# A change to a kernel

A Trainium2 kernel in Tile for eight cores. Each change is traced through the code before it is run; then its result is given, and at the end why.

## The inputs

From the reference program:

~~~python
kernel_name = 'mk_early_fusion_d1_tok_img1024_r4_a8685e'
~~~

The reference program's inputs, by name, type and shape, before any split over the cores:

~~~text
x: bfloat16 [8, 256, 64, 2]
txt: bfloat16 [8, 512, 256]
L0_tok_log_dt: bfloat16 [256]
L0_tok_inv_A_real: bfloat16 [256, 64]
L0_tok_A_imag: bfloat16 [256, 64]
L0_tok_B_ri: bfloat16 [256, 64, 2]
L0_attn_Wq: bfloat16 [256, 1024]
L0_attn_Wk: bfloat16 [256, 256]
L0_attn_Wv: bfloat16 [256, 256]
L0_attn_Wo: bfloat16 [1024, 256]
L0_ffn_Wr: bfloat16 [256, 8]
L0_ffn_br: bfloat16 [8]
L0_ffn_W1: bfloat16 [8, 256, 512]
L0_ffn_b1: bfloat16 [8, 512]
L0_ffn_W2: bfloat16 [8, 512, 256]
L0_ffn_b2: bfloat16 [8, 256]
~~~

## The kernel

This version passes the check below. Parts that the changes do not touch are left out, as marked.

~~~python
import numpy as np
import concourse.bass as bass
import concourse.tile as tile
from concourse import mybir
from concourse.libnrt import PhysicalAddress, logical_to_physical_core_id
from concourse.replica_groups import get_dma_mask_from_physical
F32 = mybir.dt.float32
I32 = mybir.dt.int32
F16 = mybir.dt.float16
BF16 = mybir.dt.bfloat16
ACT = mybir.ActivationFunctionType
ALU = mybir.AluOpType
GROUPS = [list(range(8))]
EPS = 1e-5
NTXT = 512
NTOK = 256
L = 768
def input_shard_spec():
    c = ("core_a", "core_b", "hbm")
    return {
        "x": (None, c, None, None),
        "txt": (c, None, None),
        "L0_tok_log_dt": (c,),
        "L0_tok_inv_A_real": (c, None),
        "L0_tok_A_imag": (c, None),
        "L0_tok_B_ri": (c, None, None),
    }
def rope_table():
    inv = 1.0 / 10000.0 ** (np.arange(0, 64, 2, dtype=np.float64) / 64)
    f = np.arange(L, dtype=np.float64)[None, :] * inv[:, None]
    cos, sin = np.cos(f), np.sin(f)
    c64 = np.concatenate([cos, cos], 0)
    s64 = np.concatenate([-sin, sin], 0)
    return np.stack([np.tile(t, (2, 1)) for t in (c64, s64, -s64)], 1).astype(np.float16)
NS = 15
def routing_tables():
    tri = np.triu(np.ones((128, 128)), 1).astype(np.float16)
    rows = np.zeros((128, 96), np.float32)
    rows[:, 0:4] = 128.0 * np.arange(4)
    rows[:, 4:68] = np.tril(np.ones((8, 8)), -1).reshape(-1)
    rows[:, 68:84] = np.arange(16)
    rows[0:8, 84:92] = np.eye(8)
    rows[:, 92:96] = np.arange(512).reshape(4, 128).T
    tri = np.concatenate([tri, np.tile(np.arange(128, dtype=np.float16), (128, 1))], 1)
    return tri, rows
def kernel(tc, ins, outs):
    nc = tc.nc
    out = outs[0]
    PS = bass.MemoryType.PSUM
    pe, dve, act, pool = nc.tensor, nc.vector, nc.scalar, nc.gpsimd
    cs_d = nc.inline_tensor(rope_table(), name="rope_cs")
    tri, rows = routing_tables()
    tri_d = nc.inline_tensor(tri, name="tri")
    rows_d = nc.inline_tensor(rows, name="rows")
    code_d = nc.inline_tensor(np.tile(7 - np.arange(16, dtype=np.int32) % 8, (128, 1)), name="code")
    tokens_in = nc.dram_tensor("tokens_in", [NTXT, 256], F16)
    slots_out = nc.dram_tensor("slots_out", [NS * 128, 256], F16)
    idb_d = nc.inline_tensor(np.eye(128, dtype=np.float32), name="ident_f32")
    with (
        tc.tile_pool(name="w", bufs=1) as wp,
        tc.tile_pool(name="wk", bufs=2) as wk,
        tc.tile_pool(name="pp", bufs=1) as pp,
        tc.tile_pool(name="sh", bufs=1) as sh_pool,
        tc.tile_pool(name="sh2", bufs=1) as sh2_pool,
        tc.tile_pool(name="ps_s", bufs=2, space=PS) as ps_s,
        tc.tile_pool(name="ps_o", bufs=2, space=PS) as ps_o,
        tc.tile_pool(name="ps_m", bufs=2, space=PS) as ps_m,
    ):
        act.preload_act_table_set("natural_log_exp_and_others")
        txt_sb = wp.tile([128, 4, 256], BF16, name="txt_sb")
        nc.sync.dma_start(txt_sb[:], ins["txt"][0].rearrange("(t p) d -> p t d", p=128))
        idf = wp.tile([128, 128], F32, name="idf")
        nc.scalar.dma_start(idf[:], idb_d[:])
        wqk = wp.tile([128, 2, 1280], BF16, name="wqk")
        nc.sync.dma_start(wqk[:, :, 1024:1280], ins["L0_attn_Wk"][:, :].rearrange("(k p) n -> p k n", p=128))
        wq_src = ins["L0_attn_Wq"][:, :].rearrange("(k p) (a s g d) -> p k a s g d", p=128, a=2, s=2, g=4)
        wq_dst = wqk[:, :, 0:1024].rearrange("p k (a g s d) -> p k a g s d", a=2, g=4, s=2)
        def load_wq(a):
            for s in range(2):
                for k in range(2):
                    nc.sync.dma_start(wq_dst[:, k, a, :, s, :], wq_src[:, k, a, s])
        load_wq(0)
        a32 = wp.tile([32, 2, 64], BF16, name="a32")
        b32 = wp.tile([32, 64, 2], BF16, name="b32")
        ldt = wp.tile([32, 1], BF16, name="ldt")
        nc.scalar.dma_start(ldt[:], ins["L0_tok_log_dt"][:].unsqueeze(1))
        nc.scalar.dma_start(a32[:, 0, :], ins["L0_tok_inv_A_real"][:, :])
        nc.sync.dma_start(a32[:, 1, :], ins["L0_tok_A_imag"][:, :])
        cs = wp.tile([128, 3, L], F16, name="cs")
        nc.sync.dma_start(cs[:], cs_d[:, :, :])
        nc.sync.dma_start(b32[:], ins["L0_tok_B_ri"][:, :, :])
        xs = wp.tile([128, 2, 64, 2], BF16, name="xs")
        nc.sync.dma_start(
            xs[:], ins["x"][:, :, :, :].rearrange("c h n r -> (c h) (n r)").rearrange("(t p) f -> p t f", p=128)
            .rearrange("p t (n r) -> p t n r", r=2)
        )
        wv = wp.tile([128, 2, 256], BF16, name="wv")
        nc.sync.dma_start(wv[:], ins["L0_attn_Wv"][:, :].rearrange("(k p) n -> p k n", p=128))
        load_wq(1)
        wo = wp.tile([128, 8, 256], BF16, name="wo")
        wr = wp.tile([128, 2, 8], BF16, name="wr")
        br = wp.tile([128, 8], BF16, name="br")
        b1r = wp.tile([32, 128], BF16, name="b1r")
        b2s = wp.tile([128, 256], BF16, name="b2s")
        b1s = wp.tile([128, 512], BF16, name="b1s")
        wcat = wp.tile([128, 8, 2048], BF16, name="wcat")
        w1 = wcat[:, :, 0:1024].rearrange("p e (k n) -> p e k n", k=2)
        w2 = wcat[:, :, 1024:2048].rearrange("p e (k n) -> p e k n", k=4)
        tri_sb = wp.tile([128, 256], F16, name="tri_sb")
        ones = wp.tile([128, 128], F16, name="ones16")
        rows_sb = wp.tile([128, 96], F32, name="rows_sb")
        code = wp.tile([128, 16], I32, name="code_sb")
        for m in (b1s, b2s):
            pool.memset(m[:], 0.0)
        pool.memset(ones[:], 1.0)
        def late_loads():
            nc.sync.dma_start(wo[:], ins["L0_attn_Wo"][:, :].rearrange("(k p) n -> p k n", p=128))
            nc.sync.dma_start(wr[:], ins["L0_ffn_Wr"][:, :].rearrange("(k p) n -> p k n", p=128))
            nc.sync.dma_start(br[:], ins["L0_ffn_br"][:].partition_broadcast(128))
            nc.sync.dma_start(b1r[:], ins["L0_ffn_b1"][:, :].rearrange("e (f p) -> (e f) p", p=128))
            nc.sync.dma_start(b2s[0:8, :], ins["L0_ffn_b2"][:, :])
            nc.sync.dma_start(code[:], code_d[:, :])
        def load_experts():
            for name, k, c, n in [("L0_ffn_W1", i, 512 * i, 512) for i in range(2)] + [("L0_ffn_W2", i, 1024 + 256 * i, 256) for i in range(4)]:
                nc.sync.dma_start(wcat[:, :, c:c + n], ins[name][:, k * 128:(k + 1) * 128, :].rearrange("e p n -> p e n"))
        late_loads()
        load_experts()
        nc.sync.dma_start(b1s[0:8, :], ins["L0_ffn_b1"][:, :])
        nc.sync.dma_start(tri_sb[:], tri_d[:, :])
        nc.sync.dma_start(rows_sb[:], rows_d[:, :])
        idh = wp.tile([128, 128], F16, name="idh")
        dve.tensor_copy(idh[:], idf[:])
        idb = wp.tile([128, 128], BF16, name="idb")
        dve.tensor_copy(idb[:], idf[:])
        idf_ones = wp.tile([128, 1], F32, name="ones")
        dve.memset(idf_ones[:], 1.0)
        wsw = wp.tile([128, 2, 256], BF16, name="wsw")
        for kt in range(2):
            src = wqk[:, kt, 1024:1280].rearrange("p (h s d) -> p h s d", s=2, d=32)
            dst = wsw[:, kt, :].rearrange("p (h s d) -> p h s d", s=2, d=32)
            for s in range(2):
                dve.tensor_copy(dst[:, :, s, :], src[:, :, 1 - s, :])
        eps = wp.tile([128, 1], F32, name="eps")
        dve.memset(eps[:], EPS)
        xnT = wp.tile([128, 2, L], F16, name="xnT")
        qx = [wp.tile([128, 8, 2, 256], F16, name="qx%d" % i) for i in range(2)]
        kT = wp.tile([128, 2, 2, L], F16, name="kT")
        vt = wp.tile([128, 6, 4, 65], F16, name="vt")
        dve.memset(vt[:, :, :, 64:65], 1.0)
        xtok = wp.tile([128, 2, 256], F32, name="xtok")
        def copy(eng, dst, src):
            if eng is act:
                act.activation(dst, src, ACT.Copy)
            else:
                eng.tensor_copy(dst, src)
        def resid(t):
            return xtok[:, t, :] if t < 2 else txt_sb[:, t - 2, :]
        def layer_norm(srcs, dst, tag):
            n = len(srcs)
            mv = wk.tile([128, n, 2], F32, name="mv" + tag, tag="mv" + tag)
            for i, s in enumerate(srcs):
                st = wk.tile([128, 6], F32, name="st" + tag, tag="st")
                dve.bn_stats(st[:], s)
                dve.bn_aggr(mv[:, i, :], st[:])
            r = wk.tile([128, n], F32, name="rs" + tag, tag="rs" + tag)
            act.activation(r[:], mv[:, :, 1], ACT.Ln, bias=eps[:])
            act.activation(r[:], r[:], ACT.Exp, scale=-0.5)
            nb = wk.tile([128, n], F32, name="nb" + tag, tag="nb" + tag)
            dve.scalar_tensor_tensor(nb[:], mv[:, :, 0], -1.0, r[:], op0=ALU.mult, op1=ALU.mult)
            for i, s in enumerate(srcs):
                if i % 2 == 0:
                    act.activation(dst[:, i, :], s, ACT.Identity, scale=r[:, i:i + 1], bias=nb[:, i:i + 1])
                else:
                    dve.tensor_scalar(dst[:, i, :], s, r[:, i:i + 1], nb[:, i:i + 1], op0=ALU.mult, op1=ALU.add)
        def transpose_x(xn, n, dstT, c0, eng):
            pt = ps_m.tile([128, 2, n, 128], F16, name="pt", tag="m")
            for i in range(n):
                for k in range(2):
                    pe.transpose(pt[:, k, i, :], xn[:, i, k * 128:(k + 1) * 128], idh[:])
            copy(eng, dstT[:, :, c0:c0 + 128 * n], pt[:].rearrange("p k a b -> p k (a b)"))
        def project_k(kps, c0, n):
            m = len(kps)
            sh = [128, m, n]
            t = wk.tile([128, 2, m, n], F16, name="t_rope", tag="t_rope", bufs=2)
            for v in range(2):
                ps = ps_m.tile([128, m, n], F32, name="ps_k", tag="m")
# ... lines 187 to 194 left out
        def project_q(j, blk, eng):
            c0 = (256, 512, 0)[blk]
            ps = ps_m.tile([128, 2, 256], F32, name="ps_q", tag="m")
# ... lines 198 to 201 left out
            qs = wk.tile([128, 2, 256], F16, name="qs", tag="qs")
# ... lines 203 to 209 left out
        def project_v(t, eng):
            ps = ps_m.tile([128, 256], F32, name="ps_v", tag="m")
            for k in range(2):
                pe.matmul(ps[:], xnT[:, k, t * 128:(t + 1) * 128], wv[:, k, :], start=k == 0, stop=k == 1)
            copy(eng, vt[:, t, :, 0:64], ps[:].rearrange("p (v d) -> p v d", v=4))
        def scores(j, kt, blk):
            p = pp.tile([128, 2, 2, 256], BF16, name="p", tag="p", bufs=10)
            ps = ps_s.tile([128, 2, 2, 256], F32, name="ps_s", tag="s")
            kp = j // 4
            for i in range(2):
                for s in range(2):
                    pe.matmul(ps[:, s, i, :], kT[:, kp, s, (kt + i) * 128:(kt + i + 1) * 128],
                              qx[blk % 2][:, j, s, :], start=True, stop=True)
            act.activation(p[:], ps[:], ACT.Exp, scale=0.125)
            return p
        rinv = wp.tile([128, 6, 16], F32, name="rinv")
        on_img = wp.tile([128, 2, 16, 64], F16, name="on_img")
        on_txt = wp.tile([128, 4, 16, 64], F16, name="on_txt")
        def on(t):
            return on_img[:, t:] if t < 2 else on_txt[:, t - 2:]
        part = sh2_pool.tile([128, 2, 8, 2, 2, 65], F32, name="part", offset=0)
        def weigh(j, pt):
            kp = j // 4
            po = ps_o.tile([128, 2, 2, 65], F32, name="po", tag="o")
# ... lines 234 to 243 left out
        def normalise(j, po, t0, eng):
            kp, g = divmod(j, 4)
            hv = rinv[:, t0:t0 + 2, 8 * kp:8 * kp + 8].rearrange("p t (s g) -> p s t g", g=4)[:, :, :, g]
            dve.reciprocal(hv, po[:, :, :, 64])
            ov = on(t0)[:, 0:2, 8 * kp:8 * kp + 8, :].rearrange("p t (s g) d -> p s t g d", g=4)[:, :, :, g, :]
            eng.tensor_tensor(ov, po[:, :, :, 0:64], hv.unsqueeze(3).to_broadcast([128, 2, 2, 64]), op=ALU.mult)
        h2 = wp.tile([128, 6, 256], F32, name="h2")
        def out_proj(t, eng=act):
            pt = ps_m.tile([128, 8, 128], F16, name="pt_o", tag="m")
            flat = on(t)[:, 0].rearrange("p h d -> p (h d)")
            for i in range(8):
                pe.transpose(pt[:, i, :], flat[:, i * 128:(i + 1) * 128], idh[:])
            oT = wk.tile([128, 8, 128], F16, name="oT", tag="oT")
            copy(eng, oT[:], pt[:])
            ph = ps_m.tile([128, 256], F32, name="ps_h", tag="m")
            for i in range(8):
                pe.matmul(ph[:], oT[:, i, :], wo[:, i, :], start=i == 0, stop=i == 7)
            dve.tensor_tensor(h2[:, t, :], ph[:], resid(t), op=ALU.add)
        for h in range(2):
            xn_txt = wk.tile([128, 2, 256], F16, name="xn_txt", tag="xn")
# ... lines 264 to 269 left out
        z = wk.tile([128, 2, 16], F32, name="z", bufs=1)
        s2 = wk.tile([128, 4, 16], F32, name="s2", bufs=1)
        Bs = wk.tile([128, 2, 1, 16], F32, name="Bs", bufs=1)
        C = wk.tile([128, 2, 8, 16], F16, name="C", bufs=1)
        E = wk.tile([128, 2, 4, 16], F32, name="E", bufs=1)
        BE = wk.tile([128, 2, 4, 16], F16, name="BE", bufs=1)
        W = sh_pool.tile([128, 2, 33, 16], F32, name="W", offset=0)
        T = sh_pool.tile([128, 2, 16, 16], F32, name="cT", offset=4224)
        U = sh_pool.tile([128, 2, 16, 16], F32, name="cU", offset=6272)
        snd = sh_pool.tile([128, 8, 2, 32], F32, name="snd", offset=4224)
        rcv = sh_pool.tile([128, 8, 2, 32], F32, name="rcv", offset=6272)
        Tp = sh_pool.tile([128, 2, 8, 16], F32, name="cTp", offset=20608)
        Up = sh_pool.tile([128, 2, 8, 16], F32, name="cUp", offset=21632)
        W16 = sh_pool.tile([128, 2, 16, 64], F16, name="W16", offset=8320)
        V16 = sh_pool.tile([128, 2, 33, 16], F16, name="V16", offset=22656)
        T16 = sh_pool.tile([128, 2, 32, 16], F16, name="T16", offset=12416)
        U16 = sh_pool.tile([128, 2, 32, 16], F16, name="U16", offset=14464)
        G16 = sh_pool.tile([128, 2, 4, 8, 16], F16, name="G16", offset=16512)
        def cmul(eng, dr, di, a, b, shape):
            m = shape[2]
            ar = a.to_broadcast(shape)
            t, u = (T16, U16) if a.dtype == F16 else (T, U) if eng is dve else (Tp, Up)
            t, u = t[:, :, 0:m, :], u[:, :, 0:m, :]
            eng.tensor_tensor(t, ar, b[:, 0:1].to_broadcast(shape), op=ALU.mult)
            eng.tensor_tensor(u, ar, b[:, 1:2].to_broadcast(shape), op=ALU.mult)
            eng.tensor_tensor(dr, t[:, 0], u[:, 1], op=ALU.subtract)
            eng.tensor_tensor(di, t[:, 1], u[:, 0], op=ALU.add)
        def tok_inputs():
            pr = ps_o.tile([128, 5, 16], F32, name="pr", tag="o")
# ... lines 299 to 306 left out
            pc = ps_o.tile([128, 2, 2, 64], F32, name="pc", tag="o")
# ... lines 308 to 312 left out
            prs = wk.tile([128, 5, 16], F32, name="prs", bufs=1)
# ... lines 314 to 319 left out
        def tok_mobius():
            zz = wk.tile([128, 2, 16], F32, name="zz", bufs=1)
            dve.tensor_tensor(zz[:], z[:], z[:], op=ALU.mult)
            dve.tensor_tensor(s2[:, 0, :], zz[:, 0, :], zz[:, 1, :], op=ALU.add)
            dve.tensor_scalar(s2[:, 3, :], s2[:, 0, :], -1.0, 1.0, op0=ALU.mult, op1=ALU.add)
            dve.scalar_tensor_tensor(s2[:, 1, :], z[:, 0, :], -2.0, s2[:, 0, :], op0=ALU.mult, op1=ALU.add)
            dve.tensor_scalar(s2[:, 1, :], s2[:, 1, :], 1.0, None, op0=ALU.add)
            dve.reciprocal(s2[:, 2, :], s2[:, 1, :])
            pool.memset(W[:, 0, 0, :], 1.0)
            pool.memset(W[:, 1, 0, :], 0.0)
            dve.tensor_tensor(W[:, 0, 1, :], s2[:, 3, :], s2[:, 2, :], op=ALU.mult)
            dve.scalar_tensor_tensor(W[:, 1, 1, :], z[:, 1, :], 2.0, s2[:, 2, :], op0=ALU.mult, op1=ALU.mult)
        def tok_powers(m):
            cmul(pool if m < 16 else dve, W[:, 0, m + 1:2 * m + 1, :], W[:, 1, m + 1:2 * m + 1, :],
                 W[:, :, 1:m + 1, :], W[:, :, m:m + 1, :], [128, 2, m, 16])
        def tok_late_powers():
            pool.tensor_copy(E[:, :, 0, :], W[:, :, 0, :])
            cmul(pool, E[:, 0, 1:2, :], E[:, 1, 1:2, :], W[:, :, 32:33, :], W[:, :, 32:33, :], [128, 2, 1, 16])
            cmul(pool, E[:, 0, 2:3, :], E[:, 1, 2:3, :], E[:, :, 1:2, :], E[:, :, 1:2, :], [128, 2, 1, 16])
            cmul(pool, E[:, 0, 3:4, :], E[:, 1, 3:4, :], E[:, :, 1:2, :], E[:, :, 2:3, :], [128, 2, 1, 16])
            cmul(pool, BE[:, 0], BE[:, 1], E[:], Bs[:], [128, 2, 4, 16])
            act.activation(V16[:], W[:], ACT.Copy)
            for r in range(2):
                act.activation(W16[:, r, :, 0:33].rearrange("p j a -> p a j"), W[:, r], ACT.Copy)
        def tok_table():
            d = [W16[:, r, :, 33:64].rearrange("p j a -> p a j") for r in range(2)]
            cmul(dve, d[0], d[1], V16[:, :, 1:32, :], V16[:, :, 32:33, :], [128, 2, 31, 16])
# ... lines 347 to 360 left out
        def tok_kernel(part):
            if not kps:
                kps.extend(p.tile([128, 16, 2, 8], F32, name="kps", tag=t) for p, t in ((ps_o, "o"), (ps_m, "m")))
            for j in range(4 * part, 4 * part + 4):
                for bh in range(2):
                    for r in range(2):
                        for hh in range(2):
                            h = slice(hh * 64, hh * 64 + 64)
                            rhs = G16[h, r, :, :, j].rearrange("p (k b) c -> p k b c", b=2)[:, :, bh, :]
                            pe.matmul(kps[hh][bh * 64:bh * 64 + 64, j], W16[h, r, j, :], rhs, start=r == 0, stop=r == 1)
        def tok_send():
            for hh in range(2):
                act.activation(snd[:, :, :, hh * 16:hh * 16 + 16].rearrange("p c k j -> p j k c"), kps[hh][:], ACT.Copy, scale=2.0)
            with tc.collective(replica_groups=GROUPS, shared_outs=[rcv[:]], sems=1) as cc:
                inc = cc.remote_dma_broadcast_einops(
                    rcv[:].rearrange("p c k h -> p c (k h)"), snd[:].rearrange("p c k h -> p c (k h)"),
                    remote_sem=cc.sems[0], rearrange="R P S F -> S P R F")
                cc.wait_inc(cc.sems[0], inc, acquire=[rcv[:]])
        b1T = wp.tile([128, 8, 4], F32, name="b1T")
        def ffn_setup():
            pb1 = ps_m.tile([128, 32], F32, name="pb1", tag="m")
            pe.matmul(pb1[:], b1r[:], idb[0:32, 0:32], start=True, stop=True)
            dve.tensor_copy(b1T[:].rearrange("p e f -> p (e f)"), pb1[:])
        x2T = wp.tile([128, 2, L], F16, name="x2T")
        gate = wp.tile([128, 6, 8], F32, name="gate")
        acc = h2
        def norm2(t0, nt, sparse=False):
            xn = xn2[:, t0 - 2:t0] if sparse else wk.tile([128, 2, 256], F16, name="xn2", tag="xn2", bufs=1)
            layer_norm([h2[:, t0 + i, :] for i in range(nt)], xn, "c%d" % nt)
            transpose_x(xn, nt, x2T, t0 * 128, dve)
        chosen = wp.tile([128, 2, 4, 8], F32, name="chosen")
        keep16 = wp.tile([128, 4, 8], F16, name="keep16")
        gate2 = wp.tile([128, 4, 2], F32, name="gate2")
        xn2 = wp.tile([128, 4, 256], F16, name="xn2s")
        def route(t0, nt, sparse=False):
            pl = ps_m.tile([128, 4, 8], F32, name="pl", tag="m")
            lg = wk.tile([128, 4, 8], F32, name="lg", tag="lg")
            m8 = wk.tile([128, 4, 8], F32, name="m8", tag="m8")
# ... lines 399 to 407 left out
            if sparse:
# ... lines 409 to 416 left out
                sm = wk.tile([128, 4], F32, name="sm", tag="sm")
# ... lines 418 to 421 left out
            keep = wk.tile([128, 4, 8], F32, name="keep", tag="keep")
            ex = wk.tile([128, 4, 8], F32, name="ex", tag="ex")
            dve.tensor_tensor(keep[:, 0:nt], lg[:, 0:nt], m8[:, 0:nt, 1:2].to_broadcast(sh), op=ALU.is_ge)
            dve.tensor_tensor(ex[:, 0:nt], lg[:, 0:nt], m8[:, 0:nt, 0:1].to_broadcast(sh), op=ALU.subtract)
            act.activation(ex[:, 0:nt], ex[:, 0:nt], ACT.Exp)
            dve.tensor_tensor(ex[:, 0:nt], ex[:, 0:nt], keep[:, 0:nt], op=ALU.mult)
            sm = wk.tile([128, 4], F32, name="sm", tag="sm")
            dve.reduce_sum(sm[:, 0:nt], ex[:, 0:nt], axis=mybir.AxisListType.X)
            dve.reciprocal(sm[:, 0:nt], sm[:, 0:nt])
            dve.tensor_tensor(gate[:, t0:t0 + nt, :], ex[:, 0:nt], sm[:, 0:nt].unsqueeze(2).to_broadcast(sh), op=ALU.mult)
        def bias2(t0, nt):
            g16 = wk.tile([128, 4, 8], F16, name="g16", tag="g16")
            dve.tensor_copy(g16[:, 0:nt], gate[:, t0:t0 + nt, :])
            pg = ps_m.tile([8, 4, 128], F16, name="pg", tag="m")
            for i in range(nt):
                pe.transpose(pg[:, i, :], g16[:, i, :], idh[:])
            gT = wk.tile([8, 4, 128], F16, name="gT", tag="gT", bufs=1)
            dve.tensor_copy(gT[:, 0:nt], pg[:, 0:nt])
            for i in range(0, nt, 2):
                pa = ps_m.tile([128, 2, 256], F32, name="pa", tag="m")
                for q in range(2):
                    pe.matmul(pa[:, q, :], gT[:, i + q, :], b2s[0:8, :], start=True, stop=True)
                dve.tensor_tensor(acc[:, t0 + i:t0 + i + 2, :], pa[:], h2[:, t0 + i:t0 + i + 2, :], op=ALU.add)
        res = wp.tile([128, 6, 256], BF16, name="res")
        def relu(eng, dst, src, b):
            if eng is act:
                act.activation(dst, src, ACT.Relu, bias=b)
            else:
                dve.tensor_scalar(dst, src, b, 0.0, op0=ALU.add, op1=ALU.max)
        def expert_in(e, t0, hT, engs, wide):
            if wide:
                pw = ps_s.tile([128, 4, 256], F32, name="pw", tag="s")
            for f2 in range(2):
                ph = pw[:, 2 * f2:2 * f2 + 2, :] if wide else ps_m.tile([128, 2, 256], F32, name="ph", tag="m")[:]
                for f in range(2):
                    for k in range(2):
                        c = (2 * f2 + f) * 128
                        pe.matmul(ph[:, f, :], w1[:, e, k, c:c + 128], x2T[:, k, t0 * 128:t0 * 128 + 256],
                                  start=k == 0, stop=k == 1)
                for f in range(2):
                    relu(engs[f2], hT[:, 2 * f2 + f, :], ph[:, f, :], b1T[:, e, 2 * f2 + f:2 * f2 + f + 1])
        def expert_out(e, t0, hT):
            py = ps_o.tile([128, 2, 256], F32, name="py", tag="o")
            for q in range(2):
                for f in range(4):
                    pe.matmul(py[:, q, :], hT[:, f, q * 128:(q + 1) * 128], w2[:, e, f, :], start=f == 0, stop=f == 3)
            for q in range(2):
                t = t0 + q
                dst = acc[:, t, :] if e < 7 else res[:, t, :]
                dve.scalar_tensor_tensor(dst, py[:, q, :], gate[:, t, e:e + 1], acc[:, t, :], op0=ALU.mult, op1=ALU.add)
        def ffn_steps(t0, wide):
            tiles = {}
            def enter(e):
                tiles[e] = wk.tile([128, 4, 256], BF16, name="hT", tag="hT", bufs=3)
                expert_in(e, t0, tiles[e], [act, dve], wide)
            def step(e):
                if e + 1 < 8:
                    enter(e + 1)
                expert_out(e, t0, tiles[e])
            def start():
                norm2(t0, 2)
                enter(0)
                route(t0, 2)
            def second():
                enter(1)
                bias2(t0, 2)
                expert_out(0, t0, tiles[0])
            steps = [lambda: out_proj(t0), lambda: out_proj(t0 + 1), start, second]
            steps += [lambda e=e: step(e) for e in range(1, 8)]
            steps.append(lambda: send(t0 // 2, 1))
            return steps
        posi = wp.tile([128, 2, 4], I32, name="posi")
        own = wp.tile([1, 16], I32, name="own")
        oh = wp.tile([128, 16], F16, name="oh")
        AX = mybir.AxisListType.X
        def small(shape, name):
            return wk.tile([128] + shape, F32, name=name, bufs=1)
        def dispatch():
            pc = ps_m.tile([128, 2, 4, 8], F32, name="pc", tag="m")
            pe.matmul(pc[:, 0], tri_sb[:, 0:128], keep16[:], start=True, stop=False, skip_group_check=True)
            for i in range(3):
                pe.matmul(pc[:, 0, i + 1:4], ones[:], keep16[:, i:i + 1].to_broadcast([128, 3 - i, 8]),
                          start=False, stop=False, skip_group_check=True)
            pe.matmul(pc[:, 1], ones[:], keep16[:], start=False, stop=True, skip_group_check=True)
            tot, nt, base, end = (small([8], n) for n in ("tot", "nt", "base", "end"))
            dve.reduce_sum(tot[:], pc[:, 1].rearrange("p i e -> p e i"), axis=AX)
            cmp = small([8, 4], "cmp")
            dve.tensor_tensor(cmp[:], tot[:].unsqueeze(2).to_broadcast([128, 8, 4]),
                              rows_sb[:, 0:4].unsqueeze(1).to_broadcast([128, 8, 4]), op=ALU.is_gt)
            dve.reduce_sum(nt[:], cmp[:], axis=AX)
            lm = small([8, 8], "lm")
            dve.tensor_tensor(lm[:], nt[:].unsqueeze(1).to_broadcast([128, 8, 8]),
                              rows_sb[:, 4:68].rearrange("p (a b) -> p a b", a=8), op=ALU.mult)
            dve.reduce_sum(base[:], lm[:], axis=AX)
            sh = [128, 2, 4, 8]
            pm = small([2, 4, 8], "pm")
            rank, bt, over, hi, low = (small([8], n) for n in ("rank", "bt", "over", "hi", "low"))
            flat = lambda t: t[:].rearrange("p (c i) -> p c i", c=2)
            dve.tensor_tensor(pm[:], chosen[:], pc[:, 0].unsqueeze(1).to_broadcast(sh), op=ALU.mult)
            dve.reduce_sum(flat(rank), pm[:], axis=AX)
            ge3 = small([8, 3], "ge3")
            dve.tensor_tensor(ge3[:], rank[:].unsqueeze(2).to_broadcast([128, 8, 3]),
                              rows_sb[:, 1:4].unsqueeze(1).to_broadcast([128, 8, 3]), op=ALU.is_ge)
            dve.reduce_sum(over[:], ge3[:], axis=AX)
            dve.scalar_tensor_tensor(low[:], over[:], -128.0, rank[:], op0=ALU.mult, op1=ALU.add)
            pb = small([2, 4, 8], "pb")
            dve.tensor_tensor(pb[:], chosen[:], base[:].unsqueeze(1).unsqueeze(1).to_broadcast(sh), op=ALU.mult)
            dve.reduce_sum(flat(bt), pb[:], axis=AX)
            dve.tensor_tensor(hi[:], bt[:], over[:], op=ALU.add)
            at_low = wk.tile([128, 8, 128], F16, name="at_low", tag="hT", bufs=3)
            at_hi = wk.tile([128, 8, 16], F16, name="at_hi", tag="hT_s", bufs=3)
            is_hi = wk.tile([128, 8, 16], F32, name="is_hi", tag="hT_s", bufs=3)
            dve.tensor_tensor(is_hi[:], hi[:].unsqueeze(2).to_broadcast([128, 8, 16]),
                              rows_sb[:, 68:84].unsqueeze(1).to_broadcast([128, 8, 16]), op=ALU.is_equal)
            dve.tensor_tensor(at_hi[:].rearrange("p (c i) h -> p c i h", c=2), is_hi[:].rearrange("p (c i) h -> p c i h", c=2),
                              rows_sb[:, 92:96].unsqueeze(1).unsqueeze(3).to_broadcast([128, 2, 4, 16]), op=ALU.mult)
            for q in range(8):
                dve.tensor_scalar(at_low[:, q, :], tri_sb[:, 128:256], low[:, q:q + 1], None, op0=ALU.is_equal)
            pi = ps_m.tile([128, 16], F32, name="pi", tag="m")
            for q in range(8):
                pe.matmul(pi[:], at_low[:, q, :], at_hi[:, q, :], start=q == 0, stop=q == 7)
            token = wk.tile([128, 16], I32, name="token", bufs=1)
            dve.tensor_copy(token[:], pi[:])
            for i in range(NS):
                pool.indirect_dma_start(xg[:, i, :], None, tokens_in[:, :], bass.IndirectOffsetOnAxis(ap=token[:, i:i + 1], axis=0))
            pos = small([8], "pos")
            dve.scalar_tensor_tensor(pos[:], bt[:], 128.0, rank[:], op0=ALU.mult, op1=ALU.add)
            dve.tensor_copy(posi[:].rearrange("p c i -> p (c i)"), pos[:])
            dve.tensor_tensor(end[:], base[:], nt[:], op=ALU.add)
            ge = wk.tile([1, 16, 8], F32, name="ge", tag="hT_s", bufs=3)
            dve.tensor_tensor(ge[:], end[0:1].unsqueeze(1).to_broadcast([1, 16, 8]),
                              rows_sb[0:1, 68:84].unsqueeze(2).to_broadcast([1, 16, 8]), op=ALU.is_le)
            own_f = wk.tile([1, 16], F32, name="own_f", bufs=1)
            dve.reduce_sum(own_f[:], ge[:], axis=AX)
            dve.tensor_scalar(own[:], own_f[:], 7.0, None, op0=ALU.min)
            be = small([2, 8], "be")
            dve.tensor_tensor(be[:, 0], base[:], rows_sb[:, 84:92], op=ALU.mult)
            dve.tensor_tensor(be[:, 1], end[:], rows_sb[:, 84:92], op=ALU.mult)
            be1 = small([2], "be1")
            dve.reduce_sum(be1[:], be[:], axis=AX)
            lt = small([16], "lt")
            dve.tensor_scalar(lt[:], rows_sb[:, 68:84], be1[:, 1:2], None, op0=ALU.is_lt)
            dve.scalar_tensor_tensor(oh[:], rows_sb[:, 68:84], be1[:, 0:1], lt[:], op0=ALU.is_ge, op1=ALU.mult)
            for i in range(3):
                slots_weights(i)
        def slots_weights(i):
            e = nc.values_load(own[0:1, i:i + 1], engines=[mybir.EngineType.SP], min_val=0, max_val=7,
                               skip_runtime_bounds_check_because="a count of comparisons, clamped to 7 above")
            wt[i] = wt_bufs[i % 3]
            nc.sync.dma_start(wt[i][:], wcat[:, bass.ds(e, 1), :].rearrange("p e n -> p (e n)"))
        wt, xt, ht, yt = {}, {}, {}, {}
        xg = sh_pool.tile([128, NS, 256], F16, name="xg", offset=0)
        yg = sh_pool.tile([128, 2, 4, 256], F16, name="yg", offset=7680)
        wt_bufs = [sh_pool.tile([128, 2048], BF16, name="wt%d" % i, offset=11776 + 4096 * i) for i in range(3)]
        def slots_enter(i):
            pt = ps_m.tile([128, 2, 128], F16, name="pt_s", tag="m")
            for k in range(2):
                pe.transpose(pt[:, k, :], xg[:, i, k * 128:(k + 1) * 128], idh[:])
            xt[i] = wk.tile([128, 2, 128], F16, name="xgT", tag="xgT", bufs=3)
            dve.tensor_copy(xt[i][:], pt[:])
        def slots_hidden(i):
            ph = ps_m.tile([128, 4, 128], F32, name="ph_s", tag="m")
            for f in range(4):
                c = slice(f * 128, (f + 1) * 128)
                pe.matmul(ph[:, f, :], b1s[:, c], oh[:, i:i + 1].to_broadcast([128, 128]), start=True, stop=False)
                for k in range(2):
                    pe.matmul(ph[:, f, :], wt[i][:, k * 512 + f * 128:k * 512 + (f + 1) * 128], xt[i][:, k, :], start=False, stop=k == 1)
            ht[i] = wk.tile([128, 4, 128], BF16, name="hT_s", tag="hT_s", bufs=3)
            if i % 2:
                act.activation(ht[i][:], ph[:], ACT.Relu)
            else:
                dve.tensor_scalar(ht[i][:], ph[:], 0.0, None, op0=ALU.max)
        def slots_leave(i):
            py = ps_o.tile([128, 256], F32, name="py_s", tag="o")
            pe.matmul(py[:], oh[:, i:i + 1].to_broadcast([128, 128]), b2s[:], start=True, stop=False)
            for f in range(4):
                pe.matmul(py[:], ht[i][:, f, :], wt[i][:, 1024 + f * 256:1024 + (f + 1) * 256], start=False, stop=f == 3)
            if i + 3 < NS:
                slots_weights(i + 3)
            j = i // 3
            if i % 3 == 0:
                yt[j] = wk.tile([128, 3, 256], F16, name="yt", tag="yt")
            copy(dve if i % 2 else act, yt[j][:, i % 3, :], py[:])
            if i % 3 == 2:
                nc.sync.dma_start(slots_out[j * 384:(j + 1) * 384, :].rearrange("(t p) d -> p t d", p=128), yt[j][:])
        def fetch():
            for i in range(4):
                for c in range(2):
                    pool.indirect_dma_start(yg[:, c, i, :], None, slots_out[:, :], bass.IndirectOffsetOnAxis(ap=posi[:, c, i:i + 1], axis=0))
        def combine(i):
            dve.scalar_tensor_tensor(acc[:, 2 + i, :], yg[:, 0, i, :], gate2[:, i, 0:1], h2[:, 2 + i, :], op0=ALU.mult, op1=ALU.add)
            dve.scalar_tensor_tensor(res[:, 2 + i, :], yg[:, 1, i, :], gate2[:, i, 1:2], acc[:, 2 + i, :], op0=ALU.mult, op1=ALU.add)
        def join():
            for i in range(4):
                combine(i)
            send(1, 2)
        def slot_steps():
            def st(i):
                if i < NS:
                    slots_enter(i)
                if 0 < i <= NS:
                    slots_hidden(i - 1)
                if i > 1:
                    slots_leave(i - 2)
            return [lambda i=i: st(i) for i in range(NS + 2)]
        land_img = on_txt[:].rearrange("p t h d -> p (t h d)").bitcast(BF16).rearrange("p (c d) -> p c d", c=8)
        lands = sh2_pool.tile([128, 8, 2, 512], BF16, name="lands", offset=0)
        def land_of(n):
            return lands[:].rearrange("p c b d -> p c (b d)") if n == 2 else land_img
        def send(b0, n):
            src = res[:, 2 * b0:2 * (b0 + n), :].rearrange("p t d -> p (t d)")
            land = land_of(n)
            cc = meeting[0]
            for arm in tc.SwitchCoreId([mybir.EngineType.Pool]):
                rank = arm.logical % 8
                phys = [logical_to_physical_core_id(arm.logical - rank + r, arm.node_id_4) for r in range(8)]
                root = PhysicalAddress.from_phys(phys[0], node_id=arm.node_id_4)
                cc.remote_dma(land[:, rank, :], src, remote_sem=cc.sems[n], pid=root.pnc, routing_id=root.rid,
                              dma_engine_mask=get_dma_mask_from_physical(arm.pa.phys, phys[0]))
                if rank == 0:
                    total = sum(bin(get_dma_mask_from_physical(p, phys[0])).count("1") for p in phys)
                    cc.wait_inc(cc.sems[n], total, acquire=[land])
            for q in range(2 * n):
                t = 2 * b0 + q
                nc.sync.dma_start(out[:, t * 128:(t + 1) * 128, :].rearrange("c p d -> p c d"),
                                  land[:, :, q * 256:(q + 1) * 256])
        def weave(units, steps):
            done = 0
            for i, u in enumerate(units):
                u()
                want = min(len(steps), -(-len(steps) * (i + 1) // (len(units) * 3 // 4)))
                while done < want:
                    steps[done]()
                    done += 1
        def image_tokens():
            pt = ps_m.tile([128, 2, 256], F32, name="pt_tok", tag="m")
            rcl = wk.tile([128, 2, 8, 32], F32, name="rcl", tag="t_rope", bufs=2)
# ... lines 659 to 664 left out
            xn_tok = wk.tile([128, 2, 256], F16, name="xn_tok", tag="xn")
# ... lines 666 to 670 left out
        def text_block(b, steps):
            P = {}
            def finish(j):
                po = weigh(j, {kt: P[j, kt] for kt in (2, 4)})
                dve.tensor_copy(part[:, b, j], po[:])
            def u(j, kt):
                P[j, kt] = scores(j, kt, b)
                if kt == 4 and j:
                    finish(j - 1)
            weave([lambda j=j, kt=kt: u(j, kt) for j in range(8) for kt in (2, 4)], steps)
            finish(7)
        def image_key_block(b, placed):
            P = {}
            def finish(j):
                po = weigh(j, {0: P[j]})
                dve.tensor_tensor(part[:, b, j], po[:], part[:, b, j], op=ALU.add)
                normalise(j, part[:, b, j], 2 + 2 * b, pool)
            def u(j):
                P[j] = scores(j, 0, b)
                if j:
                    finish(j - 1)
# ... lines 692 to 696 left out
        def image_query_block(placed):
            P = {}
            def finish(j):
                normalise(j, weigh(j, {kt: P[j, kt] for kt in (2, 4, 0)}), 0, dve)
            def u(j, kt):
                P[j, kt] = scores(j, kt, 2)
                if kt == 4 and j:
                    finish(j - 1)
# ... lines 705 to 710 left out
        bads = wp.tile([128, 8], F32, name="bads")
        def row_sum_check():
            flat = rinv[:].rearrange("p t h -> p (t h)")
            ok = wk.tile([128, 96], F32, name="ok", bufs=1)
            bad = wk.tile([128, 1], F32, name="bad", bufs=1)
# ... lines 716 to 719 left out
            cc = meeting[0]
            inc = cc.remote_dma_broadcast_einops(bads[:].unsqueeze(2), bad[:], remote_sem=cc.sems[0], repeat="R p f -> S p R f")
            cc.wait_inc(cc.sems[0], inc, acquire=[bads[:]])
            pn = ps_m.tile([1, 8], F32, name="pn", tag="m")
            pe.matmul(pn[:], idf_ones[:], bads[:], start=True, stop=True)
            num = wk.tile([1, 1], F32, name="num", bufs=1)
            dve.reduce_sum(num[:], pn[:], axis=mybir.AxisListType.X)
            flag = wk.tile([1, 1], mybir.dt.int32, name="flag", bufs=1)
            dve.tensor_copy(flag[:], num[:])
            return nc.values_load(flag[:], min_val=0, max_val=1024)
        def exact_attention(t, j, s):
            kp, g = divmod(j, 4)
            ps = [ps_s.tile([128, 512], F32, name="ps_x", tag="s"), ps_o.tile([128, 256], F32, name="ps_y", tag="o")]
            m = wk.tile([128, 3], F32, name="m_x", tag="m_x")
            P = wk.tile([128, L], F16, name="p_x", tag="hT", bufs=3)
            for i, (k0, n) in enumerate(((0, 512), (512, 256))):
                pe.matmul(ps[i][:], qx[t // 2 % 2 ^ 1 if t > 1 else 0][:, j, s, t % 2 * 128:t % 2 * 128 + 128], kT[:, kp, s, k0:k0 + n],
                          start=True, stop=True)
                dve.reduce_max(m[:, i:i + 1], ps[i][:], axis=mybir.AxisListType.X)
            dve.tensor_tensor(m[:, 2:3], m[:, 0:1], m[:, 1:2], op=ALU.max)
            dve.tensor_scalar(m[:, 2:3], m[:, 2:3], -0.125, None, op0=ALU.mult)
            act.activation(P[:, 0:512], ps[0][:], ACT.Exp, scale=0.125, bias=m[:, 2:3])
            act.activation(P[:, 512:768], ps[1][:], ACT.Exp, scale=0.125, bias=m[:, 2:3])
            pt = ps_m.tile([128, 6, 128], F16, name="pt_x", tag="m")
            for k in range(6):
                pe.transpose(pt[:, k, :], P[:, k * 128:(k + 1) * 128], idh[:])
            PT = wk.tile([128, 6, 128], F16, name="pT_x", tag="hT", bufs=3)
            dve.tensor_copy(PT[:], pt[:])
            po = ps_m.tile([128, 65], F32, name="po_x", tag="m")
# ... lines 749 to 751 left out
            dve.reciprocal(rinv[:, t, h:h + 1], po[:, 64:65])
            dve.tensor_scalar(on(t)[:, 0, h, :], po[:, 0:64], rinv[:, t, h:h + 1], None, op0=ALU.mult)
        def q6():
            project_q(6, 0, dve)
# ... lines 756 to 759 left out
        project_q(2, 0, dve)
        project_k([1], NTOK, NTXT)
        text_block(0, [
            lambda: tok_powers(16), lambda: project_q(4, 0, dve), tok_late_powers, tok_table, q6, tok_coeffs,
            *(lambda i=i: tok_kernel(i) for i in range(4)), tok_send, lambda: None, lambda: project_q(0, 1, pool), lambda: None])
        text_block(1, [lambda j=j: project_q(j, 1, pool) for j in (2, 4, 6)] + [ffn_setup, image_tokens]
                   + [lambda: None] * 5)
        image_key_block(0, {j + 1: [lambda j=j: project_q(j, 2, dve)] for j in range(0, 8, 2)})
        def enter_ffn(t0):
            with tc.high_priority():
                norm2(t0, 2, True)
                i = t0 - 2
                nc.sync.dma_start(tokens_in[i * 128:(i + 2) * 128, :].rearrange("(t p) d -> p t d", p=128), xn2[:, i:i + 2, :])
                route(t0, 2, True)
        def dispatch_now():
            with tc.high_priority():
                dispatch()
        def out_proj_now(t):
            with tc.high_priority():
                out_proj(t, dve)
        image_key_block(1, {1: [lambda: out_proj(2)], 3: [lambda: out_proj(3)], 5: [lambda: enter_ffn(2)]})
        for i in range(8):
            pool.memset(lands[:, i], 0.0)
        ss, sc = slot_steps(), ffn_steps(0, True)
        image_query_block({0: [lambda: out_proj_now(4)], 1: [lambda: out_proj_now(5)], 4: [lambda: enter_ffn(4)], 8: [dispatch_now],
                           19: [ss[0]], 21: [ss[1]], 23: [ss[2]]})
        for i in range(2):
            pool.memset(land_img[:, 4 * i:4 * i + 4], 0.0)
        order = [sc[0], ss[3], sc[1], ss[4], ss[5], sc[2]] + ss[6:10] + [sc[3]] + ss[10:]
        order += [fetch] + sc[4:9] + [join] + sc[9:]
        with tc.collective(replica_groups=GROUPS, shared_outs=[bads[:], land_of(2), land_of(1)], sems=3, alternate_barrier_sems=True) as cc:
            meeting[0] = cc
            for i, f in enumerate(order):
                f()
                if i == 6:
                    unsafe = row_sum_check()
        with tc.If(unsafe > 0):
# ... lines 797 to 803 left out
            for t0 in (2, 4, 0):
                for f in ffn_steps(t0, False)[:-1]:
                    f()
            with tc.collective(replica_groups=GROUPS, shared_outs=[land_of(2), land_of(1)], sems=3, alternate_barrier_sems=True) as cc:
# ... lines 808 to 811 left out
~~~

## The check

Each version is built for the chip and then run in the instruction-level simulator with its race detector on. The run must end, and the outputs must be finite and agree with the reference within bounds. A version can fail by a data race, a semaphore race, a deadlock, NaN or inf, wrong values, a read of memory that it has not written, or a refusal by the build. The simulator fills memory that was never written with NaN and refuses most reads of bytes that still belong to an earlier tile. Tile gives a tile its slot at its first write; tiles of one tag take their slots in the order in which the code first writes them, while other ready work may be reordered; a deadlock over slots is found when the kernel is built. The race detector takes semaphore waits and drains, with what follows from them, as order. Queue order serves between TensorE's matmuls and transposes, except in the row-tile case below; on another engine it does not order a compute instruction's write after an earlier compute instruction's read, whatever the distance. It also counts as data races, when nothing orders them, two engines on one PSUM bank and 32-partition quadrant, reads included; two matmuls from different row tiles of one tiling mode into one bank and quadrant; and two Pool instructions in which different Q7 cores both read or both write the same 16 partitions, the cores being counted from each operand's start partition. A wait on an engine's compute instruction covers its earlier compute instructions. Most reads of SBUF or PSUM bytes last written under another tensor's name are refused, padding included.

## Change 1, to the kernel above

~~~diff
--- before.py
+++ after.py
@@ -35,12 +35,13 @@
 NS = 15
 def routing_tables():
     tri = np.triu(np.ones((128, 128)), 1).astype(np.float16)
-    rows = np.zeros((128, 96), np.float32)
+    rows = np.zeros((128, 104), np.float32)
     rows[:, 0:4] = 128.0 * np.arange(4)
     rows[:, 4:68] = np.tril(np.ones((8, 8)), -1).reshape(-1)
     rows[:, 68:84] = np.arange(16)
     rows[0:8, 84:92] = np.eye(8)
     rows[:, 92:96] = np.arange(512).reshape(4, 128).T
+    rows[:, 96:104] = 1 + np.arange(1024).reshape(4, 2, 128).transpose(2, 1, 0).reshape(128, 8)
     tri = np.concatenate([tri, np.tile(np.arange(128, dtype=np.float16), (128, 1))], 1)
     return tri, rows
 def kernel(tc, ins, outs):
@@ -54,7 +55,7 @@
     rows_d = nc.inline_tensor(rows, name="rows")
     code_d = nc.inline_tensor(np.tile(7 - np.arange(16, dtype=np.int32) % 8, (128, 1)), name="code")
     tokens_in = nc.dram_tensor("tokens_in", [NTXT, 256], F16)
-    slots_out = nc.dram_tensor("slots_out", [NS * 128, 256], F16)
+    pairs_out = nc.dram_tensor("pairs_out", [1 + 2 * NTXT, 256], F16)
     idb_d = nc.inline_tensor(np.eye(128, dtype=np.float32), name="ident_f32")
     with (
         tc.tile_pool(name="w", bufs=1) as wp,
@@ -108,7 +109,7 @@
         w2 = wcat[:, :, 1024:2048].rearrange("p e (k n) -> p e k n", k=4)
         tri_sb = wp.tile([128, 256], F16, name="tri_sb")
         ones = wp.tile([128, 128], F16, name="ones16")
-        rows_sb = wp.tile([128, 96], F32, name="rows_sb")
+        rows_sb = wp.tile([128, 104], F32, name="rows_sb")
         code = wp.tile([128, 16], I32, name="code_sb")
         for m in (b1s, b2s):
             pool.memset(m[:], 0.0)
@@ -490,7 +491,7 @@
             steps += [lambda e=e: step(e) for e in range(1, 8)]
             steps.append(lambda: send(t0 // 2, 1))
             return steps
-        posi = wp.tile([128, 2, 4], I32, name="posi")
+        dest = wp.tile([128, 16], I32, name="dest")
         own = wp.tile([1, 16], I32, name="own")
         oh = wp.tile([128, 16], F16, name="oh")
         AX = mybir.AxisListType.X
@@ -544,9 +545,6 @@
             dve.tensor_copy(token[:], pi[:])
             for i in range(NS):
                 pool.indirect_dma_start(xg[:, i, :], None, tokens_in[:, :], bass.IndirectOffsetOnAxis(ap=token[:, i:i + 1], axis=0))
-            pos = small([8], "pos")
-            dve.scalar_tensor_tensor(pos[:], bt[:], 128.0, rank[:], op0=ALU.mult, op1=ALU.add)
-            dve.tensor_copy(posi[:].rearrange("p c i -> p (c i)"), pos[:])
             dve.tensor_tensor(end[:], base[:], nt[:], op=ALU.add)
             ge = wk.tile([1, 16, 8], F32, name="ge", tag="hT_s", bufs=3)
             dve.tensor_tensor(ge[:], end[0:1].unsqueeze(1).to_broadcast([1, 16, 8]),
@@ -564,14 +562,28 @@
             dve.scalar_tensor_tensor(oh[:], rows_sb[:, 68:84], be1[:, 0:1], lt[:], op0=ALU.is_ge, op1=ALU.mult)
             for i in range(3):
                 slots_weights(i)
+            at_pair = wk.tile([128, 8, 16], F16, name="at_pair", tag="hT_s", bufs=3)
+            dve.tensor_tensor(at_pair[:], is_hi[:], rows_sb[:, 96:104].unsqueeze(2).to_broadcast([128, 8, 16]), op=ALU.mult)
+            pd = ps_m.tile([128, 16], F32, name="pd", tag="m")
+            for q in range(8):
+                pe.matmul(pd[:], at_low[:, q, :], at_pair[:, q, :], start=q == 0, stop=q == 7)
+            dve.tensor_copy(dest[:], pd[:])
         def slots_weights(i):
             e = nc.values_load(own[0:1, i:i + 1], engines=[mybir.EngineType.SP], min_val=0, max_val=7,
                                skip_runtime_bounds_check_because="a count of comparisons, clamped to 7 above")
-            wt[i] = wt_bufs[i % 3]
-            nc.sync.dma_start(wt[i][:], wcat[:, bass.ds(e, 1), :].rearrange("p e n -> p (e n)"))
-        wt, xt, ht, yt = {}, {}, {}, {}
+            src = wcat[:, bass.ds(e, 1), :].rearrange("p e n -> p (e n)")
+            if i % 8 < 3:
+                wt[i] = [wt_bufs[i % 8][:, 1024 * h:1024 * h + 1024] for h in range(2)]
+                nc.sync.dma_start(wt_bufs[i % 8][:], src)
+                return
+            wt[i] = []
+            for h in range(2):
+                w = pp.tile([128, 2, 2, 256], BF16, name="p", tag="p", bufs=10)
+                wt[i].append(w[:].rearrange("p a b n -> p (a b n)"))
+                nc.sync.dma_start(wt[i][h], src[:, 1024 * h:1024 * h + 1024])
+        wt, xt, ht = {}, {}, {}
         xg = sh_pool.tile([128, NS, 256], F16, name="xg", offset=0)
-        yg = sh_pool.tile([128, 2, 4, 256], F16, name="yg", offset=7680)
+        yg = sh_pool.tile([128, 4, 2, 256], F16, name="yg", offset=7680)
         wt_bufs = [sh_pool.tile([128, 2048], BF16, name="wt%d" % i, offset=11776 + 4096 * i) for i in range(3)]
         def slots_enter(i):
             pt = ps_m.tile([128, 2, 128], F16, name="pt_s", tag="m")
@@ -585,7 +597,7 @@
                 c = slice(f * 128, (f + 1) * 128)
                 pe.matmul(ph[:, f, :], b1s[:, c], oh[:, i:i + 1].to_broadcast([128, 128]), start=True, stop=False)
                 for k in range(2):
-                    pe.matmul(ph[:, f, :], wt[i][:, k * 512 + f * 128:k * 512 + (f + 1) * 128], xt[i][:, k, :], start=False, stop=k == 1)
+                    pe.matmul(ph[:, f, :], wt[i][0][:, k * 512 + f * 128:k * 512 + (f + 1) * 128], xt[i][:, k, :], start=False, stop=k == 1)
             ht[i] = wk.tile([128, 4, 128], BF16, name="hT_s", tag="hT_s", bufs=3)
             if i % 2:
                 act.activation(ht[i][:], ph[:], ACT.Relu)
@@ -595,22 +607,21 @@
             py = ps_o.tile([128, 256], F32, name="py_s", tag="o")
             pe.matmul(py[:], oh[:, i:i + 1].to_broadcast([128, 128]), b2s[:], start=True, stop=False)
             for f in range(4):
-                pe.matmul(py[:], ht[i][:, f, :], wt[i][:, 1024 + f * 256:1024 + (f + 1) * 256], start=False, stop=f == 3)
-            if i + 3 < NS:
-                slots_weights(i + 3)
-            j = i // 3
-            if i % 3 == 0:
-                yt[j] = wk.tile([128, 3, 256], F16, name="yt", tag="yt")
-            copy(dve if i % 2 else act, yt[j][:, i % 3, :], py[:])
-            if i % 3 == 2:
-                nc.sync.dma_start(slots_out[j * 384:(j + 1) * 384, :].rearrange("(t p) d -> p t d", p=128), yt[j][:])
+                pe.matmul(py[:], ht[i][:, f, :], wt[i][1][:, f * 256:(f + 1) * 256], start=False, stop=f == 3)
+            if i + 8 < NS:
+                slots_weights(i + 8)
+            y = wk.tile([128, 256], F16, name="yt", tag="yt", bufs=4)
+            copy(dve if i % 2 else act, y[:], py[:])
+            puts.append(pool.indirect_dma_start(pairs_out[:, :], bass.IndirectOffsetOnAxis(ap=dest[:, i:i + 1], axis=0), y[:], None))
+            for other in puts[:-1]:
+                tc.declare_no_dep(puts[-1].ins, other.ins, reason="no two pairs share a slot")
+        puts = []
         def fetch():
-            for i in range(4):
-                for c in range(2):
-                    pool.indirect_dma_start(yg[:, c, i, :], None, slots_out[:, :], bass.IndirectOffsetOnAxis(ap=posi[:, c, i:i + 1], axis=0))
+            for h in range(2):
+                nc.sync.dma_start(yg[:, 2 * h:2 * h + 2], pairs_out[1 + 512 * h:513 + 512 * h, :].rearrange("(i c p) d -> p i c d", c=2, p=128))
         def combine(i):
-            dve.scalar_tensor_tensor(acc[:, 2 + i, :], yg[:, 0, i, :], gate2[:, i, 0:1], h2[:, 2 + i, :], op0=ALU.mult, op1=ALU.add)
-            dve.scalar_tensor_tensor(res[:, 2 + i, :], yg[:, 1, i, :], gate2[:, i, 1:2], acc[:, 2 + i, :], op0=ALU.mult, op1=ALU.add)
+            dve.scalar_tensor_tensor(acc[:, 2 + i, :], yg[:, i, 0, :], gate2[:, i, 0:1], h2[:, 2 + i, :], op0=ALU.mult, op1=ALU.add)
+            dve.scalar_tensor_tensor(res[:, 2 + i, :], yg[:, i, 1, :], gate2[:, i, 1:2], acc[:, 2 + i, :], op0=ALU.mult, op1=ALU.add)
         def join():
             for i in range(4):
                 combine(i)
@@ -785,8 +796,10 @@
                            19: [ss[0]], 21: [ss[1]], 23: [ss[2]]})
         for i in range(2):
             pool.memset(land_img[:, 4 * i:4 * i + 4], 0.0)
-        order = [sc[0], ss[3], sc[1], ss[4], ss[5], sc[2]] + ss[6:10] + [sc[3]] + ss[10:]
-        order += [fetch] + sc[4:9] + [join] + sc[9:]
+        for i in range(3, 8):
+            slots_weights(i)
+        order = [sc[0], ss[3], sc[1], ss[4], ss[5], sc[2]] + ss[6:] + [fetch, sc[3]]
+        order += sc[4:7] + [join] + sc[7:]
         with tc.collective(replica_groups=GROUPS, shared_outs=[bads[:], land_of(2), land_of(1)], sems=3, alternate_barrier_sems=True) as cc:
             meeting[0] = cc
             for i, f in enumerate(order):
~~~

### Trace

1. Hunks in order.
 - `rows` grows from 96 to 104 columns, with a 1-based pair number in columns 96:104.
 - `slots_out` [1920, 256] becomes `pairs_out` [1025, 256] in DRAM.
 - `rows_sb` grows by 32 bytes per partition.
 - `posi` becomes `dest` [128, 16] I32.
 - `pos` and its copy are removed.
 - `at_pair` (tag `hT_s`, bufs 3), `pd` (tag `m`) and the write of `dest` are added.
 - `slots_weights` now uses 8 positions: three in `wt_bufs`, five as two tiles each of tag `p` (bufs 10).
 - `yg` becomes [128, 4, 2, 256], and `slots_hidden` indexes `wt[i][0]`.
 - `slots_leave` prefetches i+8, uses `yt` with bufs 4, scatters from Pool, and calls `declare_no_dep` between scatters.
 - `fetch` becomes two SP loads, and `combine` is reindexed.
 - Weights 3..7 are loaded before `order`, and `order` changes.

2. Pair numbers. `arange(1024).reshape(4, 2, 128)` gives i*256 + c*128 + p. The transpose (2, 1, 0) makes [p, c, i], so column q is c*4 + i. `is_hi` is viewed as `"p (c i) h"`, the same order. The largest value is 1024, and F16 holds integers exactly to 2048. `fetch` reads from row 1 + 512h with `"(i c p) d -> p i c d"`: row 1 + (2h+i)*256 + c*128 + p goes to `yg[:, 2h+i, c]`. `combine` reads `yg[:, i, 0]` and `yg[:, i, 1]`, so the values match.

3. Does every row 1..1024 get written? There are 1024 pairs over 8 experts. The padded tiles number at most 8 + 7 = 15 = NS, so every pair has a slot in tiles 0..14 and its row is written. Row 0 is never read. Slots without a pair gather token 0, because `pi` is zero there, so those results are finite.

4. Does `at_pair` deadlock over `hT_s`? First writes run `is_hi`, `at_hi`, `ge`, `at_pair`. The fourth needs a slot while `is_hi` is still live. `at_hi` ends at the `pi` matmuls and `ge` at `reduce_sum(own_f...)`, neither of which depends on `at_pair`. Slots are taken from a free pool, so either one serves. `at_low` (tag `hT`, bufs 3) lives on to `pd`, and the next printed `hT` tile comes with sc[2], after dispatch. No cycle follows.

5. Weights. i = 0, 1, 2 use `wt_bufs`. ss[2] runs `slots_leave(0)`, which calls weights(8) into `wt_bufs[0]` after slot 0's matmuls have been written. The loop 3..7 then takes 10 tiles of tag `p`, each 2*2*256*2 = 2048 bytes and therefore 1024 BF16 values. They follow the score tiles, whose readers precede them in code.
 A middle trip: `slots_leave(3)` issues its last matmul on `wt[3][1]`, then weights(11) needs two `p` slots. `wt[3][0]` was last read in `slots_hidden(3)`, so both come free. The last trip is weights(14) from leave(6). 9 and 10 go to `wt_bufs[1]` and `wt_bufs[2]` from leave(1) and leave(2). Each is loaded before its `slots_hidden`. Columns k*512 + f*128 stay within 1024 in half 0, and f*256 within 1024 in half 1.

6. Order and space. `order[6]` is still ss[6], so `row_sum_check` keeps its place. `sc` has 12 steps: [3], [4:7] and [7:] cover the rest once. `yt` shrinks from 2*1536 to 4*512 bytes, and `yg` remains 4096 bytes at 7680, ending where wt0 starts (11776). `pd` is a small F32 tile in an existing `m` slot, written by TensorE and read by VectorE, which is legal.

7. `fetch` on SP reads rows that fifteen scatters wrote. Waits removed: the `slots_out` stores before the gathers, and `posi` before the gathers. The replacement is the dependency on `pairs_out`. The declarations name only pairs of puts, not put against fetch, so the read keeps its dependency on recorded writers. Whether the tracker drops a covered earlier writer is not shown, so this stays a small risk.

8. Are the scatters themselves disjoint, as `reason="no two pairs share a slot"` claims? `pd` starts at zero and adds a pair number only where a pair has that slot. A slot without a pair gets 0, and `dest` sends its row to row 0 of `pairs_out`. The claim speaks of pairs; padding slots are not pairs, and all of them share row 0.

9. Does padding occur in neighbouring tiles? There are 15*128 = 1920 slots and 1024 pairs, hence 896 padding slots. A tile holds only one expert's pairs, and at most 8 tiles can be completely full. If total tiles number T, tiles T..14 are wholly padding; otherwise partial tiles, one per expert, fill the tail. With any routing at least seven of the fifteen tiles hold padding. For seven or more such tiles to have no two within distance 3, they would need at least 25 positions; there are 15. So on every routing two scatters less than four apart both write row 0.

10. What orders such two? The `declare_no_dep` loop removes the edge between each put and every earlier one. `yt` has bufs=4, so put i+4 follows put i through the rewrite of its y slot; puts 1, 2 or 3 apart have no such chain. The data waits of put i+1 are on its own copy into `y` and on `dest`. The copies alternate between ACT and VectorE and do not wait for put i to land. Sharing the Pool queue is no completion order: the Trainium skill, on DMA engines, states that DMAs on the same engine or queue are not ordered and that only the completion semaphore orders them. It also warns that repeated destination rows within one scatter keep only one writer's data; here the padding slots of one tile all gather token 0 and use the same weights and biases, so they write the same data.

11. So two unordered DMA writes meet at row 0, 512 bytes of DRAM. The values there do not matter to the output, but the check counts two accesses to the same memory that nothing orders. An open point is whether the detector resolves the indices of an indirect write. If it does, row 0 collides; if it takes the whole tensor, the scatters overlap anyway. Only a detector that passes over indirect destinations or honours the declaration would stay silent.

12. Weighing. Slots, indices, weights and numerics close. The remaining faults are the unordered scatters to row 0, certain by count, and the lesser question of step 7, also a race. Wrong values are not expected, since row 0 is never read. The forecast is a data race on `pairs_out` between neighbouring scatters, with some chance that the detector does not see it.

Verdict before the run: it fails with a data race (chance of passing: 42 in 100).

### Result

The version failed with a data race.

~~~text
concourse.bass_interp.WorkerRaceCondition: Worker process crashed during simulation: 2 (exit code 1), 5 (exit code 1)
Worker 2 raised bass_rust.RaceCondition: Single-core race (core 1)
WRITE(pairs_out) without proper synchronization with prior op WRITE(pairs_out) that updates DMASW0_88 to 48, but this WRITE only waited on DMASW0_88 >= 32. Both are SDMA packets (numbered per (queue, engine) ring, over the whole run, in the order their producers registered them): prior is packets on SWDGE queue 0 (qPoolDynamic) engines 11,12,13,14,15 (#16 on engine 0); current is packets on SWDGE queue 0 (qPoolDynamic) engines 0,1,2,3,4,5,6,7,8,9,10,11,12,13,14,15 (#19 on engine 0): the two DMAs spray these bytes over their engines differently (or the simulator does not know which engine moves [cut]
Prior Instruction I-2410 :  PL DMACopy wait:S[DVE_88]>=272 out=[dt.float16@pairs_out_set:[[256, 1025], [1, 256]]] in=[dt.float16@yt_2406_set:[[256, 128], [1, 256]], dt.int32@dest_310_set+1:[[16, 128], [1, 1]], R[Pool_last_index_2408]] queue=qPoolDynamic mode=Copy oob_is_err=True cce_op=AluOpType.bypass single_packet=False ant_dge_precooked=False  update:S[DMASW0_88]+=16 layer=timed_kernel
Current Instruction I-2598 :  PL DMACopy wait:S[Activation_88]>=125 out=[dt.float16@pairs_out_set:[[256, 1025], [1, 256]]] in=[dt.float16@yt_2594_set:[[256, 128], [1, 256]], dt.int32@dest_310_set+4:[[16, 128], [1, 1]], R[Pool_last_index_2596]] queue=qPoolDynamic mode=Copy oob_is_err=True cce_op=AluOpType.bypass single_packet=False ant_dge_precooked=False  update:S[DMASW3_88]+=16 layer=timed_kernel
~~~

## Why change 1 failed

Another version passed the same check. Against the failing version:

~~~diff
--- before.py
+++ after.py
@@ -41,7 +41,7 @@
     rows[:, 68:84] = np.arange(16)
     rows[0:8, 84:92] = np.eye(8)
     rows[:, 92:96] = np.arange(512).reshape(4, 128).T
-    rows[:, 96:104] = 1 + np.arange(1024).reshape(4, 2, 128).transpose(2, 1, 0).reshape(128, 8)
+    rows[:, 96:104] = 16 + np.arange(1024).reshape(4, 2, 128).transpose(2, 1, 0).reshape(128, 8)
     tri = np.concatenate([tri, np.tile(np.arange(128, dtype=np.float16), (128, 1))], 1)
     return tri, rows
 def kernel(tc, ins, outs):
@@ -55,7 +55,7 @@
     rows_d = nc.inline_tensor(rows, name="rows")
     code_d = nc.inline_tensor(np.tile(7 - np.arange(16, dtype=np.int32) % 8, (128, 1)), name="code")
     tokens_in = nc.dram_tensor("tokens_in", [NTXT, 256], F16)
-    pairs_out = nc.dram_tensor("pairs_out", [1 + 2 * NTXT, 256], F16)
+    pairs_out = nc.dram_tensor("pairs_out", [16 + 2 * NTXT, 256], F16)
     idb_d = nc.inline_tensor(np.eye(128, dtype=np.float32), name="ident_f32")
     with (
         tc.tile_pool(name="w", bufs=1) as wp,
@@ -567,7 +567,7 @@
             pd = ps_m.tile([128, 16], F32, name="pd", tag="m")
             for q in range(8):
                 pe.matmul(pd[:], at_low[:, q, :], at_pair[:, q, :], start=q == 0, stop=q == 7)
-            dve.tensor_copy(dest[:], pd[:])
+            dve.tensor_tensor(dest[:], pd[:], rows_sb[:, 68:84], op=ALU.max)
         def slots_weights(i):
             e = nc.values_load(own[0:1, i:i + 1], engines=[mybir.EngineType.SP], min_val=0, max_val=7,
                                skip_runtime_bounds_check_because="a count of comparisons, clamped to 7 above")
@@ -618,7 +618,7 @@
         puts = []
         def fetch():
             for h in range(2):
-                nc.sync.dma_start(yg[:, 2 * h:2 * h + 2], pairs_out[1 + 512 * h:513 + 512 * h, :].rearrange("(i c p) d -> p i c d", c=2, p=128))
+                nc.sync.dma_start(yg[:, 2 * h:2 * h + 2], pairs_out[16 + 512 * h:528 + 512 * h, :].rearrange("(i c p) d -> p i c d", c=2, p=128))
         def combine(i):
             dve.scalar_tensor_tensor(acc[:, 2 + i, :], yg[:, i, 0, :], gate2[:, i, 0:1], h2[:, 2 + i, :], op0=ALU.mult, op1=ALU.add)
             dve.scalar_tensor_tensor(res[:, 2 + i, :], yg[:, i, 1, :], gate2[:, i, 1:2], acc[:, 2 + i, :], op0=ALU.mult, op1=ALU.add)
~~~

The rule is the checker's: two DMA writes to the same bytes need an order between them. The message names `WRITE(pairs_out)` against `WRITE(pairs_out)`, I-2410 using `dest` column 1 and I-2598 using column 4.

`pd` adds a pair number only where a slot holds a pair, so padding slots keep 0 and `dest` sends them to row 0. Pair rows 1 to 1024 are distinct, so by the code row 0 is the only row two scatters can share. That both tiles held padding is therefore inferred; the data is not printed. `tc.declare_no_dep` removes the edge between puts. `yt` has `bufs=4`, so its reuse ties put 4 to put 0, not to put 1. Sharing the Pool queue gives no completion order, as the Trainium skill's DMA page states.

The repair starts pairs at row 16 and takes the maximum of `pd` and `rows_sb[:, 68:84]`, which is 0 to 15. Padding in tile i then goes to row i, and `pairs_out` and `fetch` shift to match. This cures the overlap between scatters and makes the declaration true. Repeats within one scatter remain, in rows never read.

A chip would not be harmed: the failing `fetch` reads rows 1 to 1024 only, so whichever write lands in row 0 is unused. Only the checker objects.

The trace in hindsight. The forecast was right. Steps 8 to 10 decided it: padding shares row 0, the declaration removes the edges, and `bufs=4` leaves puts 1 to 3 apart unordered. The reported columns 1 and 4 are 3 apart.

Step 9 is false in one phrase: "partial tiles, one per expert, fill the tail". `base` places each expert's tiles in sequence, so a partial tile ends its expert's run anywhere among the 15. The count stands: 15 - 8 = 7 padded tiles, and spacing of 4 needs 1 + 6*4 = 25 positions.

Step 11's doubt is settled: the detector reports indirect writes despite the declaration, and since the repair passes with the declarations kept, it evidently goes by rows. Step 7's doubt about `fetch` did not materialise: the passing version keeps the same dependency structure.

To carry over. When a change declares several indirect scatters independent, trace the destination of unused slots as well as real ones: a shared default row makes their writes overlap, and neither a common queue nor a buffer ring longer than the distance between them orders them.
